# A change to a kernel

A Trainium2 kernel in raw Bass. Each change is traced through the code before it is run; then its result is given, and at the end why.

## The inputs

From the reference program:

~~~python
kernel_name = 'mk_conv_seq_d2_conv_nchw128_54ff0b'
~~~

The reference program's inputs, by name, type and shape:

~~~text
x: float32 [8, 128, 64, 64]
L0_conv_qkv_w: float32 [384, 128]
L0_conv_proj_w: float32 [128, 128]
L0_conv_attn_gn_g: float32 [128]
L0_conv_attn_gn_b: float32 [128]
L0_conv_he_dw_w: float32 [384, 1, 3, 3]
L0_conv_he_gn1_g: float32 [384]
L0_conv_he_gn1_b: float32 [384]
L0_conv_he_pw_w: float32 [384, 384]
L0_conv_he_gn2_g: float32 [384]
L0_conv_he_gn2_b: float32 [384]
L0_conv_alpha: float32 [1]
L0_conv_ffn_w1: float32 [256, 128]
L0_conv_ffn_gn1_g: float32 [256]
L0_conv_ffn_gn1_b: float32 [256]
L0_conv_ffn_w2: float32 [128, 256]
L0_conv_ffn_gn2_g: float32 [128]
L0_conv_ffn_gn2_b: float32 [128]
L1_conv_Wq: float32 [16, 128]
L1_conv_bq: float32 [16]
L1_conv_Wk: float32 [16, 128]
L1_conv_bk: float32 [16]
L1_conv_Wv: float32 [128, 128]
L1_conv_bv: float32 [128]
L1_conv_Wo: float32 [128, 128]
L1_conv_bo: float32 [128]
L1_conv_gamma: float32 [1]
~~~

## The kernel

This version passes the check below. Parts that the changes do not touch are left out, as marked.

~~~python
import concourse.bass as bass
from concourse import mybir
from contextlib import ExitStack
import numpy as np
from collections import namedtuple
B, C, H, W = 8, 128, 64, 64
N1 = H * W
HH = H // 2
N0 = HH * HH
NH, HD = 8, 16
KEEP = N0 // 2
NT = N0 // 128
PAIRS = NH // 2
R = 16
MT1 = N1 // 128
NCH = N1 // 512
TERMS = [(0, 0), (0, 1), (1, 0), (1, 1), (0, 2), (2, 0)]
KS = 16 * len(TERMS)
KA = KS + 3
# ... lines 20 to 25 stand in the diff
ON_ACT = [split() for h in range(NH)]
ON_DVE = [[[[i for i in range(4 * g, 4 * g + 4) if i not in c[g]] for g in range(2)] for c in ON_ACT[h]] for h in range(NH)]
def running(tables):
    n, upto = 0, {}
    for h in range(NH):
        for k in range(COUNTS):
            for g in range(2):
                n += len(tables[h][k][g])
                upto[h, k, g] = n
    return upto, n
ACT_UPTO, ACT_ALL = running(ON_ACT)
DVE_UPTO, DVE_ALL = running(ON_DVE)
V_AG, V_AB, V_H1G, V_H1B, V_H2G, V_H2B, V_F1G, V_F1B, V_F2G, V_F2B = 0, 1, 2, 5, 8, 11, 14, 16, 18, 19
V_BQK, V_BV, V_BO, V_ALPHA, V_GAMMA, NVEC = 20, 21, 22, 23, 24, 25
# ... lines 40 to 43 left out
GN_IND = [0, 1, 1, 4, 0]
Norm = namedtuple("Norm", "fin per at sem bank bn mv st gg gv sc sh sm")
class Chain:
# ... lines 47 to 55 left out
    def step(self):
        self.n += 1
        self.eng.sem_inc(self.sem, 1)
    def link(self, ins):
        self.did(ins)
        self.wait()
# ... lines 62 to 64 left out
def dwt_attention_kernel(nc, x, qkvT, projT, dw, pwT, w1T, w2T, qk1T, wv, woT, vec, cst, cstT, out,
                         images=B, taps=None):
    fp32, bf16, u32 = mybir.dt.float32, mybir.dt.bfloat16, mybir.dt.uint32
    ALU, ACT, AX = mybir.AluOpType, mybir.ActivationFunctionType, mybir.AxisListType
    ctx = ExitStack()
    with ctx:
# ... lines 71 to 74 left out
        scr0 = nc.dram_tensor("scr0", [2, NH, len(TERMS), HD, N0], bf16, kind="Internal").ap()
        scr1 = nc.dram_tensor("scr1", [3, 128, N0], bf16, kind="Internal").ap()
        scrL = nc.dram_tensor("scrL", [3, 128, N0], fp32, kind="Internal").ap()
        scrX = nc.dram_tensor("scrX", [B, 128, N1], fp32, kind="Internal").ap()
        scrO = nc.dram_tensor("scrO", [NH, HD, N0], fp32, kind="Internal").ap()
        scrD = nc.dram_tensor("scrD", [NH, N0], fp32, kind="Internal").ap()
# ... lines 81 to 86 left out
        w_qk1 = sb("w_qk1", [128, 32])
        w_vo = sb("w_vo", [128, 128])
        vecs = sb("vecs", [128, NVEC])
# ... lines 90 to 97 left out
        mhalf = sb("mhalf", [128, 128])
        arena = sb("arena", [128, 2 * NT, N0])
        work = sb("work", [128, 14, N0])
# ... lines 101 to 104 left out
        ON = sb("ON", [128, 4, 128])
# ... lines 106 to 108 left out
        VT = sb("VT", [128, NT, NH, HD + 1])
# ... lines 110 to 130 left out
        MK = sb("MK", [128, 2, NT], u32)
# ... lines 132 to 135 left out
        SSM = sb("SSM", [128, 128])
        RN = sb("RN", [128, 128])
# ... lines 138 to 156 left out
        def units(a, n):
            return flat[:, a * N0:(a + n) * N0]
        def places(a, n):
            return shelf[:, a * N0:(a + n) * N0]
        JA, JD = work[:, 12:14, :], work[:, 2:4, :]
# ... lines 162 to 165 left out
        JDu = JD.bitcast(u32)
        Xin, DW = places(0, 4), work[:, 4:6, :]
        SQ, RE = places(0, 2), places(0, 2).rearrange("p (k c) -> p k c", c=128)
        DN, Y = work[:, 0:3, :], work[:, 3:6, :]
        PT = places(6, 3).bitcast(bf16).rearrange("p (a n) -> p a n", a=3)
        LL, QK = places(9, 1), places(10, 2)
        w_v, w_oT = arena[:, 0, 0:128], arena[:, 0, 128:256]
        XQ, DL, GA = units(0, 4), arena[:, 4:7, :], units(7, 1)
        DL0, X1 = units(4, 1), units(12, 4)
        OC, OB = units(5, 1), units(6, 1)
        HF = units(4, 8).rearrange("p (o n) -> p o n", o=2)
        F2 = HF[:, 1, :]
        Q1 = units(8, 1)
        PT1 = units(9, 2).bitcast(bf16)[:, 0:3 * N0].rearrange("p (a n) -> p a n", a=3)
        PS = ctx.enter_context(nc.psum_tensor("PS", [128, 8, 512], fp32))
        def bank2(k):
            return PS[:, 2 * k:2 * k + 2, :].rearrange("p a n -> p (a n)")
        def sumcell(l1):
            return PS[0:1, 0, 0:1] if l1 else PS[0:1, 4, 0:1]
        def turncell(l1):
            return PS[0:24, 1, 0:128] if l1 else PS[0:24, 4, 128:256]
        def maxbank(c, k, both):
            if not both:
                return 4 if k % 2 == 0 else 7
            return 6 if c == 0 and k % 2 else 4
        def pairbanks(k, both):
            return 2 if both or k % 2 == 0 else 0
        def scores(h, i):
            return arena[:, (h % 2) * NT + i, :]
        def qp(h):
# ... lines 196 to 202 stand in the diff
        s = {n: sem("s_" + n) for n in names}
        block = ctx.enter_context(nc.Block())
        @block.sync
        def _(sp):
            def load_x(b, part):
                sp.dma_start(Xin[:, 2 * N0 * part:2 * N0 * part + 2 * N0],
                             x[bass.ds(b, 1), :, 2 * N0 * part:2 * N0 * part + 2 * N0].rearrange("a c n -> c (a n)")).then_inc(s["xin"], 16)
            def load_parts(b):
                sp.wait_ge(s["pv"], b * (NH * NT) + (NH - 1) * NT)
                for o in range(3):
                    sp.dma_start(DL[:, o, :], scrL[o]).then_inc(s["dld"], 16)
                sp.dma_start(XQ, x[bass.ds(b, 1)].rearrange("a c n -> c (a n)")).then_inc(s["xl"], 16)
            def load_head(h):
                done = s["hq%d" % (h % 3)]
                for w in range(2):
                    sp.dma_start(QK0[0:KS, h % 3, w, :], scr0[w, h].rearrange("j d n -> (j d) n")).then_inc(done, 16)
            def store_planes(n, t, made):
                sp.wait_ge(s[made], (n + 1) * 2)
                for j, pair in enumerate(TERMS):
                    for w in range(2):
                        if pair[w] == t:
                            sp.dma_start(scr0[w, :, j, :, :], PT[:, t, w * N0:w * N0 + N0]).then_inc(s["scrw"], 16)
            def load_done(b, first):
# ... lines 226 to 236 left out
                sp.dma_start(OB[rows],
                             scrD[heads].unsqueeze(1).to_broadcast([NH - 1 if first else 1, HD, N0])).then_inc(s["ol"], 16)
# ... lines 239 to 270 left out
            def slots(b, l0, l1, more=True):
# ... lines 272 to 285 left out
                for h in range(-1, NH + 1):
                    if l0 and h == NH - 1:
                        load_parts(b)
                        if more:
                            sp.wait_ge(s["dls"], (b + 1) * 48)
                            sp.sem_inc(s["free"], 1)
                            load_x(b + 1, 0)
                    if head(h):
                        sp.wait_ge(s["tpt"], b * NH + h + 1)
                        for p in range(3):
                            sp.dma_start(QK0[KS + p:KS + p + 1, h % 3, 0:1, :].rearrange("p h (i n) -> p (h i) n", n=128),
                                         TPT[8 * p:8 * p + 8, h % 2, :]).then_inc(s["qt"], 16)
# ... lines 298 to 310 left out
                    if l0 and h == NH - 1:
                        sp.wait_ge(s["xg"], (b + 1) * 4)
                        sp.sem_inc(s["free"], 1)
# ... lines 314 to 316 left out
            def between(f, n, fin, opn):
                if fin:
                    load_done(f, False)
                if opn:
                    store_planes(n, 0, "p0")
                    store_planes(n, 1, "p1")
                    store_planes(n, 2, "p2")
                    sp.wait_ge(s["vt"], (n + 1) * 2)
                    sp.sem_inc(s["free"], 1)
                    sp.wait_ge(s["scrw"], (n + 1) * 192)
                    for h in range(3):
                        load_head(h)
                if fin:
# ... lines 330 to 338 left out
                    sp.dma_start(scrX[bass.ds(f, 1)].rearrange("a c n -> c (a n)"), X1).then_inc(s["xs"], 16)
# ... lines 340 to 343 left out
            for dst, src in ((w_qkv, qkvT), (w_proj, projT), (w_dw, dw), (w_pw, pwT), (w_1, w1T), (w_2, w2T),
                             (w_qk1, qk1T), (w_v, wv), (w_oT, woT), (vecs, vec), (cons, cst), (indT, cstT)):
# ... lines 346 to 363 left out
        def _(pe):
            mm = nc.tensor.matmul
            def slots(b, l0, l1):
# ... lines 367 to 371 left out
                def score(h, i):
                    if not head(h):
                        return
                    if i >= 1 or h >= 1 and not l1:
                        pe.wait_ge(s["eva"], (b * NH + h) * NT + i)
                    elif h == 0:
                        pe.wait_ge(s["vt"], (b + 1) * 2)
                        pe.wait_ge(s["qn"], (b + 1) * 4)
                        pe.wait_ge(s["kon"], b + 1)
                        need(pe, s["q1c"], b)
                    elif h == 1:
                        pe.wait_ge(s["eva"], (b * NH + h) * NT)
# ... lines 384 to 387 left out
                    for c in range(2):
                        last = mm(PS[:, c, :], qp(h)[0:KS, 128 * i:128 * i + 128], kp(h)[0:KS, 512 * c:512 * c + 512],
                                  start=True, stop=True)
                    last.then_inc(s["S"], 1)
                def found_sum(h):
# ... lines 393 to 395 left out
                    if l1 and h + 1 < NH:
                        pe.wait_ge(s["eva"], (b * NH + h + 2) * NT)
                    elif l1:
                        pe.wait_ge(s["p"], (b * NH + h) * NT)
                    mm(sumcell(l1), FOUND[:, h % 2, :], mhalf[:, 0:1], start=True, stop=True).then_inc(s["fsum"], 1)
                def turn(h):
                    if not head(h):
                        return
                    pe.wait_ge(s["tp"], b * NH + h + 1)
                    mm(turncell(l1), TP[:, h % 2].rearrange("p a i -> p (a i)"), identb[:, :],
                       start=True, stop=True).then_inc(s["tt"], 1)
                def score_t(h, mt):
# ... lines 408 to 411 left out
                    else:
                        pe.wait_ge(s["qt"], (b * NH + h + 1) * 48)
                    for c in range(2):
                        last = mm(PS[:, c if l1 else 2 + c, :], kp(h)[0:KA, 128 * mt:128 * mt + 128], qp(h)[0:KA, 512 * c:512 * c + 512],
                                  start=True, stop=True)
                    last.then_inc(s["st"], 1)
                def weigh(h, mt):
# ... lines 419 to 423 left out
                    for q in range(4):
                        last = mm(PS[32 * q:32 * q + HD + 1, 7, 0:256], VT[:, mt, h, :],
                                  scores(h, mt)[:, 256 * q:256 * q + 256], start=(mt == 0), stop=(mt == NT - 1),
                                  tile_position=(0, 32 * q))
                    last.then_inc(s["pv"], 1)
                def maxima(c, k):
# ... lines 430 to 447 left out
                    mm(PS[:, maxbank(c, k, l0), :], QP1[0:KS, c * 512 + 128 * i:c * 512 + 128 * i + 128], KP1[0:KS, 512 * w:512 * w + 512],
                       start=True, stop=True).then_inc(s["m"], 1)
                def maxrow(c):
# ... lines 451 to 453 left out
                    mm(PS[0:12, 4, 0:128], MP[:, :, :].rearrange("p a i -> p (a i)"), identb[:, :],
                       start=True, stop=True).then_inc(s["mt"], 1)
                def l1_score(j, k):
# ... lines 457 to 461 left out
                    for t in range(2):
                        mt = 2 * k + t
                        last = mm(PS[:, pairbanks(k, l0) + t, :], KP1[0:KA, 128 * mt:128 * mt + 128], QP1[0:KA, j * 512:j * 512 + 512],
                                  start=True, stop=True)
                    last.then_inc(s["st1"], 1)
                def l1_weigh(j, k, halves=(0, 1)):
# ... lines 468 to 475 left out
                    for t in halves:
                        mt = 2 * k + t
                        for i in range(4):
                            last = mm(PS[:, 5 + i // 2, 136 * (i % 2):136 * (i % 2) + 129],
                                      P1[:, (16 * j + k) % 3, t, 128 * i:128 * i + 128], V1[:, mt, :],
                                      start=(mt == 0 and i % 2 == 0), stop=(mt == MT1 - 1), skip_group_check=True)
                    if halves[-1] == 1:
                        last.then_inc(s["pv1"], 1)
                def l1_turn(j):
# ... lines 485 to 488 left out
                    for i in range(4):
                        last = mm(PS[:, 4, 128 * i:128 * i + 128], ON[:, i, :], ident, start=True, stop=True)
                    last.then_inc(s["nt"], 1)
# ... lines 492 to 662 left out
            def between(f, n, fin, opn):
                def proj(h):
# ... lines 665 to 667 left out
                    mm(PS[:, h, :], w_proj[:, :], OC[:, 512 * h:512 * h + 512], start=True, stop=True).then_inc(s["pj"], 1)
                def group(g):
                    N = NORM[g]
# ... lines 671 to 678 left out
                    for k in range(GN_BLK[g]):
                        last = mm(PS[0:32, N.bank, 0:2], inds[:, GN_IND[g] + k, :], N.st[:, k, :], start=(k == 0),
                                  stop=(k == GN_BLK[g] - 1))
                    last.then_inc(s[N.sem + "2"], 1)
                def ungroup(g):
                    N = NORM[g]
# ... lines 685 to 688 left out
                    for k in range(GN_BLK[g]):
                        last = mm(PS[:, N.bank, 8 + 2 * k:10 + 2 * k], indT[:, GN_IND[g] + k, :], N.gg[:, :], start=True, stop=True)
                    last.then_inc(s[N.sem + "5"], 1)
                def ffn1(k):
# ... lines 693 to 699 left out
                    mm(PS[:, k % 4, :], w_1[:, 128 * o:128 * o + 128], X1[:, 512 * ch:512 * ch + 512],
                       start=True, stop=True).then_inc(s["f1"], 1)
                def ffn2(ch):
                    if not fin:
                        return
                    pe.wait_ge(s["ge"], f * 8 + 2 * (ch // 2) + 2)
                    if ch >= 4:
                        pe.wait_ge(s["f2c"], f * 8 + ch - 3)
                    for o in range(2):
                        last = mm(PS[:, ch % 4, :], w_2[:, o, :], HF[:, o, 512 * ch:512 * ch + 512], start=(o == 0), stop=(o == 1))
                    last.then_inc(s["f2"], 1)
                def qk1():
                    if not fin:
                        return
# ... lines 714 to 727 stand in the diff
                        last = mm(PS[:, 2 + k % 2, 128 * m:128 * m + 128], X1[:, 128 * mt:128 * mt + 128], w_vo[:, :],
                                  start=True, stop=True)
                    last.then_inc(s["v1p"], 1)
                def qk0(i):
                    if not opn:
                        return
                    g, h = divmod(i, 2)
                    if i == 0:
                        pe.wait_ge(s["ll"], n + 1)
                        need(pe, s["qn"], n * 4)
                        if fin:
                            pe.wait_ge(s["y1"], f * NCH + 2)
                    else:
                        pe.wait_ge(s["sq"], n * 4 + i)
                    if i == 1:
                        pe.wait_ge(s["vt"], n * 2 + 1)
                    mm(PS[:, 4, :], w_qkv[:, 128 * g:128 * g + 128], LL[:, 512 * h:512 * h + 512], start=True, stop=True)\
                        .then_inc(s["qk"], 1)
                def squares():
                    if not opn:
                        return
                    pe.wait_ge(s["sq"], n * 4 + 4)
                    for nt in range(NT):
                        for g in range(2):
                            k = nt * 2 + g
                            last = mm(PS[:, 4, 8 * k:8 * k + 8], SQ[:, g * N0 + nt * 128:g * N0 + nt * 128 + 128], headind,
                                      start=True, stop=True)
                    last.then_inc(s["ss"], 1)
                def values0(h):
                    if not opn:
                        return
                    pe.wait_ge(s["ll"], n + 1)
                    if h == 0:
                        pe.wait_ge(s["sq"], n * 4 + 1)
                    else:
                        pe.wait_ge(s["ssm"], n + 1)
                    for m in range(4):
                        mt = 4 * h + m
                        last = mm(PS[:, 4, m * 128:m * 128 + 128], LL[:, mt * 128:mt * 128 + 128], w_qkv[:, 256:384],
                                  start=True, stop=True)
                    last.then_inc(s["v"], 1)
                def spread(i):
# ... lines 770 to 772 left out
                    if i == 0:
                        pe.wait_ge(s["re"], n + 1)
                        pe.wait_ge(s["vt"], n * 2 + 2)
                    else:
                        pe.wait_ge(s["qn"], n * 4 + i)
                    for m in range(4):
                        nt = 4 * h + m
                        last = mm(PS[:, 4, m * 128:m * 128 + 128], RE[:, nt * 2 + g, :], ident, start=True, stop=True)
                    last.then_inc(s["rb"], 1)
                def conv(k, h, row):
                    if not opn:
                        return
                    if row == 0:
                        pe.wait_ge(s["pad"], n * 3 + k + 1)
                        if k >= 1:
                            pe.wait_ge(s["ye"], n * (2 * NPE) + 2 * (k - 1) + h + 1)
                    for t in range(3):
                        last = mm(PS[:, 5 + h, :].rearrange("p (y x) -> p y x", x=HH), diag[:, 9 * k + 3 * row + t, :],
                                  PAD[:, k, 16 * h + row:16 * h + row + 16, t:t + HH],
                                  start=(row == 0 and t == 0), stop=(row == 2 and t == 2))
                    if row == 2:
                        last.then_inc(s["cv"], 1)
                def points(o, h):
# ... lines 796 to 802 left out
                    for k in range(3):
                        last = mm(PS[:, 5 + h, :], w_pw[:, k, 128 * o:128 * o + 128], Y[:, k, 512 * h:512 * h + 512],
                                  start=(k == 0), stop=(k == 2))
                    last.then_inc(s["pw"], 1)
# ... lines 807 to 845 left out
                ffn2(2)
                ffn2(3)
                ffn2(4)
                group(1)
                ffn2(5)
                ungroup(1)
                spread(2)
                ffn2(6)
                spread(3)
                ffn2(7)
                points(0, 0)
                group(4)
                points(0, 1)
                ungroup(4)
                points(1, 0)
                points(1, 1)
                points(2, 0)
                values1(0)
                points(2, 1)
                qk1()
                group(2)
                values1(1)
                values1(2)
                ungroup(2)
                values1(3)
                values1(4)
                values1(5)
                values1(6)
                values1(7)
            pe.wait_ge(s["w"], 16 * 12)
            mm(PS[:, 0, 0:128], w_v[:, :], w_oT[:, :], start=True, stop=True)
            mm(PS[:, 1, 0:1], w_oT[:, :], vecs[:, V_BV:V_BV + 1], start=True, stop=True).then_inc(s["wvo"], 1)
            pe.wait_ge(s["dset"], DSET)
            pe.wait_ge(s["dgl"], NPE)
            between(0, 0, False, True)
            slots(0, True, False)
            with pe.Fori(1, images - 1) as b:
# ... lines 883 to 889 left out
        def _(act):
            A = nc.scalar.activation
            def slots(b, l0, l1):
# ... lines 893 to 897 left out
                def evict(h, i):
# ... lines 899 to 905 left out
                    act.wait_ge(s["S"], (b * NH + h) * NT + i + 1)
                    A(scores(h, i), bank2(0), ACT.Copy, scale=0.25, accum_out=SUM[:, h % 2, i:i + 1]).then_inc(s["eva"], 1)
                def count(h, k, i):
# ... lines 909 to 913 left out
                    if m >= 2:
                        act.wait_ge(s["ca"], b * ACT_ALL + m - 1)
                    A(JKA[:, m % 2, :], scores(h, i), ACT.Sign, scale=-1.0, bias=T[:, h % 2, i:i + 1],
                      accum_out=CA[:, h % 2, i:i + 1]).then_inc(s["ca"], 1)
                def turned(h):
                    if not head(h):
                        return
                    act.wait_ge(s["tt"], b * NH + h + 1)
                    A(TPT[:, h % 2, :], turncell(l1), ACT.Copy).then_inc(s["tpt"], 1)
                def expo(h, mt):
                    if not head(h):
                        return
                    G = (b * NH + h) * NT + mt
# ... lines 927 to 929 left out
                    A(JA[:, mt % 2, :], bank2(0 if l1 else 1), ACT.Exp, scale=0.25).then_inc(s["e"], 1)
                def l1_exp(j, k):
# ... lines 932 to 936 left out
                    A(P1[:, (16 * j + k) % 3, :, :].rearrange("p t n -> p (t n)"), PS[:, u:u + 2, :].rearrange("p a n -> p (a n)"),
                      ACT.Exp, scale=0.25).then_inc(s["e1"], 1)
                def maxrow(c):
# ... lines 940 to 943 left out
                    A(MPT[:, :], PS[0:12, 4, 0:128], ACT.Copy).then_inc(s["mpt"], 1)
# ... lines 945 to 1067 left out
            def between(f, n, fin, opn):
                def band0():
# ... lines 1070 to 1072 left out
                    A(DL0, PS[:, 0:2, :].rearrange("p a n -> p (a n)"), ACT.Identity, scale=SC[:, 0:1], bias=SH[:, 0:1])\
                        .then_inc(s["dll"], 1)
                def ffn1(k):
# ... lines 1076 to 1079 left out
                    A(HF[:, o, 512 * ch:512 * ch + 512], PS[:, k % 4, :], ACT.Copy).then_inc(s["hc"], 1)
                def gelu(i):
# ... lines 1082 to 1085 left out
                    v = HF[:, o, N0 * q:N0 * q + N0]
                    A(v, v, ACT.Gelu, scale=SC[:, o:o + 1], bias=SH[:, o:o + 1]).then_inc(s["ge"], 1)
                def ffn2(ch):
                    if not fin:
                        return
                    act.wait_ge(s["f2"], f * 8 + ch + 1)
                    A(F2[:, 512 * ch:512 * ch + 512], PS[:, ch % 4, :], ACT.Copy).then_inc(s["f2c"], 1)
                def norm2(q):
                    if not fin:
                        return
                    act.wait_ge(s["gs"], f * 3 + 3)
                    v = F2[:, N0 * q:N0 * q + N0]
                    A(v, v, ACT.Identity, scale=SC[:, 0:1], bias=SH[:, 0:1]).then_inc(s["f2n"], 1)
                def qk1():
# ... lines 1100 to 1106 stand in the diff
                    if t == 0:
                        act.wait_ge(s["q1c"], f + 1)
                        A(PT1[:, 0, :], Q1, ACT.Copy).then_inc(s["p10"], 1)
                    else:
                        act.wait_ge(s["r11"], f + 1)
                        A(PT1[:, 1, :], Q1, ACT.Copy).then_inc(s["p11"], 1)
                def values1(k):
                    if not fin:
                        return
                    act.wait_ge(s["v1p"], f * 8 + k + 1)
                    A(V1[:, 4 * k:4 * k + 4, 0:128], PS[:, 2 + k % 2, :].rearrange("p (m c) -> p m c", c=128), ACT.Copy)\
                        .then_inc(s["v1c"], 1)
                def qk0(i):
                    if not opn:
# ... lines 1121 to 1123 left out
                    act.wait_ge(s["qk"], n * 4 + i + 1)
                    A(QK[:, 512 * i:512 * i + 512], PS[:, 4, :], ACT.Copy).then_inc(s["qkc"], 1)
                def square(i):
                    if not opn:
                        return
                    if i == 0:
                        act.wait_ge(s["pad"], (n + 1) * 3)
                    act.wait_ge(s["qk"], n * 4 + i + 1)
                    act.wait_ge(s["qkc"], n * 4 + i + 1)
                    A(SQ[:, 512 * i:512 * i + 512], PS[:, 4, :], ACT.Square).then_inc(s["sq"], 1)
                def values0(h):
# ... lines 1135 to 1137 left out
                    A(VT[:, 4 * h:4 * h + 4, :, 0:HD], PS[:, 4, :].rearrange("p (m h d) -> p m h d", h=NH, d=HD), ACT.Copy)\
                        .then_inc(s["vt"], 1)
                def part0(t, g):
# ... lines 1141 to 1144 left out
                    else:
                        act.wait_ge(s["r1"], n * 2 + g + 1)
                    A(PT[:, t, N0 * g:N0 * g + N0], QK[:, N0 * g:N0 * g + N0], ACT.Copy).then_inc(s["p%d" % t], 1)
                def conv(k, h):
                    if not opn:
                        return
                    if k == 0 and h == 0:
                        act.wait_ge(s["pad"], (n + 1) * 3)
                    act.wait_ge(s["cv"], n * (2 * NPE) + 2 * k + h + 1)
                    act.wait_ge(s["bc"], n * 6 + 2 * k + h + 1)
                    A(Y[:, k, 512 * h:512 * h + 512], PS[:, 5 + h, :], ACT.Copy).then_inc(s["ye"], 1)
                def silu(k):
# ... lines 1157 to 1163 left out
                    A(Y[:, k, :], Y[:, k, :], ACT.Silu, scale=SCH[:, k:k + 1], bias=SHH[:, k:k + 1]).then_inc(s["si"], 1)
                def points(o, h):
# ... lines 1166 to 1171 left out
                    A(DN[:, o, 512 * h:512 * h + 512], PS[:, 5 + h, :], ACT.Copy).then_inc(s["de"], 1)
                def band(o):
# ... lines 1174 to 1177 left out
                    A(DN[:, o, :], DN[:, o, :], ACT.Identity, scale=SCH[:, o:o + 1], bias=SHH[:, o:o + 1]).then_inc(s["dn"], 1)
# ... lines 1179 to 1222 left out
                silu(0)
                silu(1)
                silu(2)
                ffn2(6)
                ffn2(7)
                part0(0, 1)
                points(0, 0)
                part0(1, 0)
                points(0, 1)
                part0(1, 1)
                norm2(0)
                norm2(1)
                points(1, 0)
                norm2(2)
                norm2(3)
                points(1, 1)
                values1(0)
                points(2, 0)
                points(2, 1)
                qk1()
                part1(0)
                values1(1)
                values1(2)
                part1(1)
                values1(3)
                band(0)
                values1(4)
                values1(5)
                band(1)
                values1(6)
                band(2)
                values1(7)
            act.wait_ge(s["wvo"], 1)
            A(w_vo[:, :], PS[:, 0, 0:128], ACT.Copy).then_inc(s["ws"], 1)
            act.wait_ge(s["dset"], DSET)
            between(0, 0, False, True)
# ... lines 1259 to 1267 left out
        def _(dve):
            V = nc.vector
            def slots(b, l0, l1):
# ... lines 1271 to 1278 left out
                def counted(h, k, g):
                    if ON_ACT[h][k][g]:
                        dve.wait_ge(s["ca"], b * ACT_ALL + ACT_UPTO[h, k, g])
                    if ON_DVE[h][k][g]:
                        dve.wait_ge(s["cd"], b * DVE_ALL + DVE_UPTO[h, k, g])
                def centre(h, g):
                    if not head(h):
                        return
                    dve.wait_ge(s["eva"], (b * NH + h) * NT + 4 * g + 4)
                    V.tensor_scalar(T[:, h % 2, cols(g)], SUM[:, h % 2, cols(g)], 1.0 / N0, None, ALU.mult).then_inc(s["t"], 1)
                def update(h, k, g):
# ... lines 1290 to 1293 left out
                    if ON_ACT[h][k][g]:
                        V.scalar_tensor_tensor(t, CA[:, h % 2, cols(g)], -0.5 / GAIN[k], t, ALU.mult, ALU.add).then_inc(s["t"], 1)
                    else:
                        cp.link(V.scalar_tensor_tensor(t, CD[:, h % 2, cols(g)], 1.0 / GAIN[k], t, ALU.mult, ALU.add))
                        V.tensor_scalar(t, t, -KEEP / GAIN[k], None, ALU.add).then_inc(s["t"], 1)
                def count(h, k, i):
# ... lines 1300 to 1304 left out
                    if m >= 2:
                        dve.wait_ge(s["cd"], b * DVE_ALL + m - 1)
                    V.tensor_scalar(JKD[:, m % 2, :], scores(h, i), T[:, h % 2, i:i + 1], None, ALU.is_ge, ALU.add,
                                    accum_out=CD[:, h % 2, i:i + 1]).then_inc(s["cd"], 1)
                def excess(h, g):
# ... lines 1310 to 1313 left out
                    cp.link(V.tensor_scalar(e, CA[:, h % 2, cols(g)], -0.5, 0.25, ALU.mult, ALU.add))
                    cp.did(V.tensor_scalar(FL[:, h % 2, cols(g)].bitcast(u32), e.bitcast(u32), 0x80000000, 0x3FFFFFFF,
# ... lines 1316 to 1328 left out
                def flip(h, i):
# ... lines 1330 to 1333 left out
                    cp.did(V.tensor_scalar(JDu[:, c, :], JDu[:, c, :], FL[:, h % 2, i:i + 1].bitcast(u32), None, ALU.bitwise_xor))
# ... lines 1335 to 1342 left out
                def match(h):
# ... lines 1344 to 1346 left out
                    m8u = M8[:, c].rearrange("p i j -> p i j").bitcast(u32)
                    cp.wait()
                    cp.did(V.tensor_scalar(AE[:, c, :].bitcast(u32), EC[:, c, :].bitcast(u32), 0x7FFFFFFF, None, ALU.bitwise_and))
                    cp.link(V.tensor_tensor(m8u, m8u, FL[:, c, :].bitcast(u32).unsqueeze(2).to_broadcast([128, NT, 8]), ALU.bitwise_xor))
                    cp.did(V.tensor_tensor(OH[:, c], AE[:, c, :].unsqueeze(2).to_broadcast([128, NT, 8]),
                                           window.unsqueeze(1).to_broadcast([128, NT, 8]), ALU.subtract))
                    cp.link(V.tensor_tensor(PM[:, c, :, 1:8], M8[:, c, :, 0:7], M8[:, c, :, 1:8], ALU.add))
                    cp.link(V.tensor_tensor(OH[:, c], OH[:, c], OH[:, c], ALU.mult))
                    cp.link(V.tensor_scalar(OH[:, c], OH[:, c], 0.25, None, ALU.is_lt))
                    V.tensor_reduce(FOUND[:, c, :], OH[:, c], AX.XY, ALU.add).then_inc(s["fnd"], 1)
                def middle(h):
# ... lines 1358 to 1360 left out
                    cp.link(V.tensor_tensor(PM[:, c, :, 1:8], PM[:, c, :, 1:8], OH[:, c, :, 1:8], ALU.mult))
                    cp.link(V.tensor_reduce(TS[:, c, :], PM[:, c, :, 1:8], AX.X, ALU.add))
                    cp.did(V.scalar_tensor_tensor(TF[:, c, :], TS[:, c, :], 0.5, T[:, c, :], ALU.mult, ALU.add))
                def bisect(h):
# ... lines 1365 to 1367 left out
                    with dve.Fori(0, BISECT):
                        V.tensor_tensor(TN[:, :], LO[:, :], HI[:, :], ALU.add)
                        dve.drain()
                        V.tensor_scalar(TN[:, :], TN[:, :], 0.5, None, ALU.mult)
                        dve.drain()
                        for i in range(NT):
                            V.tensor_scalar(JD[:, i % 2, :], scores(h, i), TN[:, i:i + 1], None, ALU.is_ge, ALU.add,
# ... lines 1375 to 1388 left out
                    V.tensor_tensor(TN[:, :], LO[:, :], TN[:, :], ALU.add)
                    dve.drain()
                    V.tensor_scalar(TF[:, h % 2, :], TN[:, :], 0.5, None, ALU.mult)
                    dve.drain()
                def threshold(h):
# ... lines 1394 to 1397 left out
                    cp.link(V.tensor_scalar(FOUNDI[:, :], sumcell(l1), -2.0, None, ALU.mult))
                    found = dve.value_load(FOUNDI[0:1, 0:1], min_val=0, max_val=N0)
                    with dve.If(found < N0):
                        bisect(h)
                    cp.link(V.tensor_scalar(TP[:, c, 0, :], TF[:, c, :], -4.0, None, ALU.mult))
                    cp.link(V.scalar_tensor_tensor(TR[:, c, :], TF[:, c, :], -4.0, TP[:, c, 0, :], ALU.mult, ALU.subtract))
                    cp.link(V.tensor_copy(TP[:, c, 1, :], TR[:, c, :]))
                    V.tensor_tensor(TP[:, c, 2, :], TR[:, c, :], TP[:, c, 1, :], ALU.subtract).then_inc(s["tp"], 1)
                def mask(h, mt):
# ... lines 1407 to 1409 left out
                    V.scalar_tensor_tensor(scores(h, mt), bank2(0 if l1 else 1), 0.0, JA[:, mt % 2, :], ALU.is_ge, ALU.mult)\
# ... lines 1411 to 1414 left out
                def mix(h, t):
# ... lines 1416 to 1421 left out
                    elif t == "s":
                        cp.wait(made["a"])
                        cp.did(V.tensor_tensor(D[0], D[0], D[2], ALU.add))
# ... lines 1425 to 1427 left out
                    elif t == 2:
                        cp.wait(made[0])
                        cp.did(V.scalar_tensor_tensor(GA, GA, -1.0, D[1], ALU.mult, ALU.subtract))
# ... lines 1431 to 1433 left out
                    else:
                        cp.wait(made[1])
                        cp.did(V.tensor_tensor(D[0], D[0], D[1], ALU.add))
                    made[t] = cp.n
                def base(h, k):
# ... lines 1439 to 1444 left out
                    cp.did(V.scalar_tensor_tensor(v, v, 1.2, g.rearrange("p (y x) -> p y x", x=HH), ALU.mult, ALU.add))
                    made["b%d" % k] = cp.n
                def based(h):
# ... lines 1448 to 1450 left out
                    dve.sem_inc(s["xg"], 4)
# ... lines 1452 to 1474 left out
                def parts(c):
# ... lines 1476 to 1479 left out
                    cp.link(V.tensor_reduce(MM[:, :], MX[:, c % 2], AX.X, ALU.max))
                    cp.link(V.tensor_scalar(MP[:, 0, :], MM[:, :], -1.0, None, ALU.mult))
                    cp.link(V.scalar_tensor_tensor(MR[:, :], MM[:, :], -1.0, MP[:, 0, :], ALU.mult, ALU.subtract))
                    cp.link(V.tensor_copy(MP[:, 1, :], MR[:, :]))
                    V.tensor_tensor(MP[:, 2, :], MR[:, :], MP[:, 1, :], ALU.subtract).then_inc(s["mp"], 1)
                def l1_norm(j):
# ... lines 1486 to 1490 left out
                    cp.link(V.reciprocal(RD[:, :].rearrange("p (k i) -> p k i", i=2), o[:, :, :, 128]))
                    cp.link(V.tensor_scalar(RD[:, :], RD[:, :], vecs[:, V_GAMMA:V_GAMMA + 1], None, ALU.mult))
                    for k in range(2):
                        last = V.tensor_tensor(ON[:, 2 * k:2 * k + 2, :], o[:, k, :, 0:128],
                                               RD[:, 2 * k:2 * k + 2].unsqueeze(2).to_broadcast([128, 2, 128]), ALU.mult)
                    last.then_inc(s["on"], 1)
                def l1_out(j):
# ... lines 1498 to 1502 left out
                    V.scalar_tensor_tensor(YO[:, j % 2, :], PS[:, 4, :], gbo[:, 0:1], XR[:, j % 2, :],
                                           ALU.add, ALU.add).then_inc(s["y1"], 1)
# ... lines 1505 to 1720 left out
            def between(f, n, fin, opn):
# ... lines 1722 to 1726 left out
                def heads_out():
# ... lines 1728 to 1730 left out
                    V.tensor_tensor(OC, OC, OB, ALU.mult).then_inc(s["oc"], 1)
# ... lines 1732 to 1737 left out
                def moments(g):
                    N = NORM[g]
# ... lines 1740 to 1747 left out
                    ch.link(V.tensor_tensor(N.st[:, 0:nb, 1], N.mv[:, 0:nb, 0], N.mv[:, 0:nb, 0], ALU.mult))
                    ch.link(V.tensor_tensor(N.st[:, 0:nb, 1], N.st[:, 0:nb, 1], N.mv[:, 0:nb, 1], ALU.add))
                    V.tensor_copy(N.st[:, 0:nb, 0], N.mv[:, 0:nb, 0]).then_inc(s[N.sem + "1"], 1)
                def variance(g):
                    N = NORM[g]
# ... lines 1753 to 1756 left out
                    ch.link(V.tensor_scalar(N.gg[:, :], PS[0:32, N.bank, 0:2], 1.0 / GN_CH[g], None, ALU.mult))
                    ch.link(V.tensor_tensor(N.gv[:, 0:1], N.gg[:, 0:1], N.gg[:, 0:1], ALU.mult))
                    ch.link(V.tensor_tensor(N.gv[:, 0:1], N.gg[:, 1:2], N.gv[:, 0:1], ALU.subtract))
                    V.tensor_scalar(N.gv[:, 0:1], N.gv[:, 0:1], 0.0, 1e-6, ALU.max, ALU.add).then_inc(s[N.sem + "3"], 1)
                def scales(g):
                    N = NORM[g]
# ... lines 1763 to 1768 left out
                    ch.link(V.tensor_tensor(N.sc[:, 0:nb], bc[:, :, 1], vecs[:, GN_G[g]:GN_G[g] + nb], ALU.mult))
                    ch.link(V.tensor_tensor(N.sm[:, 0:nb], bc[:, :, 0], N.sc[:, 0:nb], ALU.mult))
                    V.tensor_tensor(N.sh[:, 0:nb], vecs[:, GN_B[g]:GN_B[g] + nb], N.sm[:, 0:nb], ALU.subtract)\
                        .then_inc(s["gs" if N.fin else "hs"], 1)
                def add0(k):
# ... lines 1774 to 1777 left out
                    V.tensor_tensor(pixels(X1, k), pixels(XQ, k), DL0.rearrange("p (y x) -> p y x", x=HH), ALU.add).then_inc(s["x1"], 1)
# ... lines 1779 to 1791 left out
                def add2(q):
                    if not fin:
                        return
                    dve.wait_ge(s["f2n"], f * 4 + q + 1)
                    v = X1[:, N0 * q:N0 * q + N0]
                    V.tensor_tensor(v, v, F2[:, N0 * q:N0 * q + N0], ALU.add).then_inc(s["x2"], 1)
                def part1(t):
                    if not fin:
                        return
                    if t == 1:
                        dve.wait_ge(s["p10"], f + 1)
                        V.tensor_tensor(Q1, Q1, PT1[:, 0, :], ALU.subtract).then_inc(s["r11"], 1)
                    else:
                        dve.wait_ge(s["p11"], f + 1)
                        V.tensor_tensor(PT1[:, 2, :], Q1, PT1[:, 1, :], ALU.subtract).then_inc(s["p12"], 1)
                def clamp():
                    if not opn:
# ... lines 1809 to 1814 stand in the diff
                    dve.wait_ge(s["rb"], n * 4 + i + 1)
                    dve.wait_ge(s["qkc"], n * 4 + i + 1)
                    v = QK[:, 512 * i:512 * i + 512]
                    V.tensor_tensor(v, v, PS[:, 4, :], ALU.mult).then_inc(s["qn"], 1)
                def part0(t, g):
                    if not opn:
                        return
                    v = QK[:, N0 * g:N0 * g + N0]
                    if t == 1:
                        dve.wait_ge(s["p0"], n * 2 + g + 1)
                        V.tensor_tensor(v, v, PT[:, 0, N0 * g:N0 * g + N0], ALU.subtract).then_inc(s["r1"], 1)
                    else:
                        dve.wait_ge(s["p1"], n * 2 + g + 1)
                        V.tensor_tensor(PT[:, 2, N0 * g:N0 * g + N0], v, PT[:, 1, N0 * g:N0 * g + N0], ALU.subtract)\
                            .then_inc(s["p2"], 1)
                def taps(k, t):
# ... lines 1831 to 1835 left out
                    if t == 0:
                        dve.wait_ge(s["pad"], (n + 1) * 3)
                        ch.did(V.tensor_scalar(o, v, w, None, ALU.mult))
                    else:
                        ch.wait(tap[k])
                        ch.did(V.scalar_tensor_tensor(o, v, w, o, ALU.mult, ALU.add))
                    tap[k] = ch.n
                    if t == 8:
                        ch.wait()
                        dve.sem_inc(s["dc%d" % k], 1)
                def conv(k, h):
# ... lines 1847 to 1853 left out
                    if k == 2 and h == 1:
                        dve.wait_ge(s["bc"], (n + 1) * 6)
                        ch.step()
                        mark["bh"] = ch.n
                def points(o, h):
# ... lines 1859 to 1862 left out
                    if o == 2 and h == 1:
                        dve.wait_ge(s["bw"], (n + 1) * 6)
                        ch.step()
                        mark["bh"] = ch.n
                taps(2, 0)
                taps(2, 1)
                taps(1, 0)
                taps(2, 2)
                heads_out()
                taps(1, 1)
                proj(0)
                proj(1)
                moments(0)
                variance(0)
                taps(2, 3)
                scales(0)
                taps(1, 2)
                add0(0)
# ... lines 1881 to 1886 stand in the diff
                ffn1(0)
                ffn1(1)
                taps(1, 4)
                ffn1(2)
                ffn1(3)
                ffn1(4)
                taps(1, 5)
                ffn1(5)
                ffn1(6)
                conv(0, 0)
                ffn1(7)
                ffn1(8)
                ffn1(9)
                ffn1(10)
# ... lines 1901 to 1963 left out
            ch.did(V.memset(mhalf[:, :], -0.5))
            ch.did(V.memset(V1[:, :, 128:129], 1.0))
            for name, n in (("pv1", 3), ("e1", 1), ("mr", 1), ("on", 1), ("mt", 1), ("mpt", 1), ("mq", 48), ("nt", 1), ("y1", 2),
                            ("out0", 16), ("out1", 16)):
                dve.sem_inc(s[name], n)
            dve.wait_ge(s["w"], 16 * 12)
            ch.did(V.tensor_copy(identb[:, :], ident))
            ch.did(V.tensor_scalar(w_dw[:, :], w_dw[:, :], 0.5, None, ALU.mult))
            ch.did(V.tensor_scalar(w_qkv[:, :], w_qkv[:, :], 0.5, None, ALU.mult))
            for c, n in ((V_AG, 2), (V_F2G, 2), (V_H2G, 6)):
                ch.did(V.tensor_scalar(vecs[:, c:c + n], vecs[:, c:c + n], 0.1, None, ALU.mult))
            ch.wait()
            ch.did(V.tensor_scalar(vecs[:, V_H2G:V_H2G + 6], vecs[:, V_H2G:V_H2G + 6], vecs[:, V_ALPHA:V_ALPHA + 1], None, ALU.mult))
            dve.wait_ge(s["ws"], 1)
            ch.link(V.tensor_tensor(gbo[:, :], PS[:, 1, 0:1], vecs[:, V_BO:V_BO + 1], ALU.add))
            ch.link(V.tensor_tensor(gbo[:, :], gbo[:, :], vecs[:, V_GAMMA:V_GAMMA + 1], ALU.mult))
# ... lines 1980 to 1990 left out
        def _(pool):
            G = nc.gpsimd
            TT = G.tensor_tensor
            def power(f, n, fin, opn, g):
                N = NORM[g]
# ... lines 1996 to 1998 left out
                TT(N.gg[:, 1:2], N.gv[:, 0:1], mhalf[0:32, 0:1], ALU.pow).then_inc(s[N.sem + "4"], 1)
            def between(f, n, fin, opn):
                pool.sem_clear(s["pimg"])
# ... lines 2002 to 2005 left out
                def pairs(k):
# ... lines 2007 to 2009 left out
                    if k == 0:
                        pool.wait_ge(s["xin"], (n + 1) * 32)
                        if fin:
                            pool.wait_ge(s["ca"], (f + 1) * ACT_ALL)
                            pool.wait_ge(s["cd"], (f + 1) * DVE_ALL)
                        TT(square(DW[:, 0, :]), x1, x2, ALU.add).then_inc(s["pimg"], 1)
                    elif k == 1:
                        pool.wait_ge(s["pimg"], 1)
                        TT(x1, x2, x1, ALU.subtract).then_inc(s["pimg"], 1)
                    elif k == 2:
                        TT(square(DW[:, 1, :]), x3, x4, ALU.add).then_inc(s["pimg"], 1)
                    else:
                        pool.wait_ge(s["pimg"], 3)
                        TT(x3, x4, x3, ALU.subtract).then_inc(s["pimg"], 1)
                def bands(k):
# ... lines 2025 to 2027 left out
                    if k == 0:
                        pool.wait_ge(s["pimg"], 4)
                        if fin:
                            pool.wait_ge(s["st"], (f * NH + NH - 1) * NT)
                        TT(LL, DW[:, 0, :], DW[:, 1, :], ALU.add).then_inc(s["ll"], 1)
                        return
                    o = PAD[:, k - 1, 1:HH + 1, 1:HH + 1]
                    if k == 1:
                        need(pool, s["cv"], n * (2 * NPE))
                        need(pool, s["bc"], n * 6)
                        last = TT(o, square(DW[:, 1, :]), square(DW[:, 0, :]), ALU.subtract)
                    elif k == 2:
                        last = TT(o, d2, d3, ALU.add)
# ... lines 2041 to 2055 stand in the diff
                    if not opn:
                        return
                    pool.wait_ge(s["p2"], (n + 1) * 2)
                    pool.wait_ge(s["vt"], (n + 1) * 2)
                    pool.sem_inc(s["pimg"], 1)
                    G.memset(QK0[KS:KA, :, 1, :], 1.0).then_inc(s["kon"], 1)
                pairs(0)
                pairs(1)
                pairs(2)
                pairs(3)
                bands(0)
                bands(1)
# ... lines 2068 to 2074 stand in the diff
                power(f, n, fin, opn, 4)
                key_ones()
                power(f, n, fin, opn, 2)
            pool.wait_ge(s["dset"], DSET)
            for k in range(NPE):
                TT(diag[:, 9 * k:9 * k + 9, :], ident.unsqueeze(1).to_broadcast([128, 9, 128]),
                   w_dw[:, 9 * k:9 * k + 9].unsqueeze(2).to_broadcast([128, 9, 128]), ALU.mult).then_inc(s["dgl"], 1)
            between(0, 0, False, True)
            with pool.Fori(1, images - 1) as b:
                between(b - 1, b, True, True)
            between(images - 2, images - 1, True, True)
            between(images - 1, images, True, False)
DSET = 15
OUTS = (NH - 1) * 128 + 64
# ... lines 2089 to 2128 left out
~~~

## The check

Each version is built for the chip and then run in the instruction-level simulator with its race detector on. The run must end, and the outputs must be finite and agree with the reference within bounds. A version can fail by a data race, a semaphore race, a deadlock, NaN or inf, wrong values, a read of memory that it has not written, or a refusal by the build. The simulator fills memory that was never written with NaN and refuses most reads of bytes that still belong to an earlier tile. The race detector takes semaphore waits and drains, with what follows from them, as order. Queue order serves between TensorE's matmuls and transposes, except in the row-tile case below; on another engine it does not order a compute instruction's write after an earlier compute instruction's read, whatever the distance. It also counts as data races, when nothing orders them, two engines on one PSUM bank and 32-partition quadrant, reads included; two matmuls from different row tiles of one tiling mode into one bank and quadrant; and two Pool instructions in which different Q7 cores both read or both write the same 16 partitions, the cores being counted from each operand's start partition. A wait on an engine's compute instruction covers its earlier compute instructions. Most reads of SBUF or PSUM bytes last written under another tensor's name are refused, padding included.

## Change 1, to the kernel above

~~~diff
--- before.py
+++ after.py
@@ -20,6 +20,7 @@
 COUNTS = 4
 BISECT = 32
 NPE = 1
+ROOT = 0.338444 * 2.0 ** -64
 GAIN = [6266.0, 9500.0, 14000.0]
 def split():
     return [[[0, 1, 2, 3], [4, 5, 6, 7]], [[0, 1, 2, 3], [4, 5, 6, 7]], [[0, 1, 2, 3], []], [[0, 1, 2, 3], [4, 5, 6, 7]]]
@@ -196,7 +197,7 @@
             return QK0[:, h % 3, 0, :]
         def kp(h):
             return QK0[:, h % 3, 1, :]
-        names = """w ws wvo xin ll pad qk sq qkc ss ssm re rb p0 r1 p1 p2 scrw hq0 hq1 hq2 v vt S eva t ca cd tp tt tpt qt
+        names = """rn w ws wvo xin ll pad qk sq qkc ss ssm re rb p0 r1 p1 p2 scrw hq0 hq1 hq2 v vt S eva t ca cd tp tt tpt qt
           st e p pv o od rd odr ol oc pj fnd fsum dll cv pw x1 dgl f1 hc ge f2 f2c f2n x2 xs q1 q1c p10 r11 p11 p12
           scrw1 qp1 v1p v1c m mr mp mt mpt mq st1 e1 pv1 on nt xr0 xr1 y1 out0 out1 dset dimg dpr pimg g1 g2 g3 g4
           g5 gs u1 u2 u3 u4 u5 hs qn ye si de dn bc bw xg xl dld dls kon dc1 dc2 free""".split()
@@ -714,14 +715,16 @@
                     pe.wait_ge(s["x2"], (f + 1) * 4)
                     for j in range(4):
                         for h in range(2):
-                            last = mm(PS[32 * j:32 * j + 32, h, :], w_qk1[:, :], X1[:, j * N0 + 512 * h:j * N0 + 512 * h + 512],
+                            last = mm(PS[32 * j:32 * j + 32, 2 + h, :], w_qk1[:, :], X1[:, j * N0 + 512 * h:j * N0 + 512 * h + 512],
                                       start=True, stop=True, tile_position=(0, 32 * j))
                     last.then_inc(s["q1"], 1)
                 def values1(k):
                     if not fin:
                         return
                     pe.wait_ge(s["x2"], f * 4 + k // 2 + 1)
-                    if k >= 2:
+                    if k < 2:
+                        pe.wait_ge(s["q1c"], f + 1)
+                    else:
                         pe.wait_ge(s["v1c"], f * 8 + k - 1)
                     for m in range(4):
                         mt = 4 * k + m
@@ -1100,7 +1103,7 @@
                     if not fin:
                         return
                     act.wait_ge(s["q1"], f + 1)
-                    A(Q1, PS[:, 0:2, :].rearrange("p a n -> p (a n)"), ACT.Identity, bias=vecs[:, V_BQK:V_BQK + 1]).then_inc(s["q1c"], 1)
+                    A(Q1, PS[:, 2:4, :].rearrange("p a n -> p (a n)"), ACT.Identity, bias=vecs[:, V_BQK:V_BQK + 1]).then_inc(s["q1c"], 1)
                 def part1(t):
                     if not fin:
                         return
@@ -1809,6 +1812,18 @@
                         return
                     dve.wait_ge(s["ss"], n + 1)
                     V.tensor_scalar(SSM[:, :], PS[:, 4, 0:128], 1e-24, None, ALU.max).then_inc(s["ssm"], 1)
+                def norms():
+                    if not opn:
+                        return
+                    dve.wait_ge(s["ssm"], n + 1)
+                    y, t = RN[:, :], JA[:, 1, 0:128]
+                    ch.link(V.tensor_scalar(y.bitcast(u32), SSM[:, :].bitcast(u32), 1, 0x7FFFFFFF, ALU.logical_shift_right, ALU.bitwise_xor))
+                    ch.link(V.tensor_scalar(y, y, ROOT, None, ALU.mult))
+                    for step in range(3):
+                        ch.link(V.tensor_tensor(t, y, y, ALU.mult))
+                        ch.link(V.scalar_tensor_tensor(t, t, -0.5, SSM[:, :], ALU.mult, ALU.mult))
+                        ch.link(V.scalar_tensor_tensor(y, t, 1.5, y, ALU.add, ALU.mult))
+                    dve.sem_inc(s["rn"], 1)
                 def normal(i):
                     if not opn:
                         return
@@ -1881,6 +1896,7 @@
                 add0(1)
                 add0(2)
                 clamp()
+                norms()
                 add0(3)
                 taps(1, 3)
                 taps(2, 4)
@@ -2041,15 +2057,10 @@
                     else:
                         last = TT(o, d3, d2, ALU.subtract)
                     last.then_inc(s["pad"], 1)
-                def norms():
-                    if not opn:
-                        return
-                    pool.wait_ge(s["ssm"], n + 1)
-                    TT(RN[:, :], SSM[:, :], mhalf[:, :], ALU.pow).then_inc(s["pimg"], 1)
                 def repeat():
                     if not opn:
                         return
-                    pool.wait_ge(s["pimg"], 5)
+                    pool.wait_ge(s["rn"], n + 1)
                     G.tensor_copy(RE.rearrange("p k (h d) -> p (k h) d", d=HD),
                                   RN[:, :].unsqueeze(2).to_broadcast([128, 128, HD])).then_inc(s["re"], 1)
                 def key_ones():
@@ -2068,7 +2079,6 @@
                 bands(2)
                 bands(3)
                 power(f, n, fin, opn, 0)
-                norms()
                 repeat()
                 power(f, n, fin, opn, 3)
                 power(f, n, fin, opn, 1)
~~~

### Trace

1. The hunks in order.
- A constant `ROOT` is added.
- Semaphore `rn` is added.
- PE `qk1` moves its output from banks 0 and 1 to banks 2 and 3.
- PE `values1(k)` gains, for k < 2, a wait on `q1c` at f + 1.
- ACT `qk1` now reads `PS[:, 2:4, :]`.
- DVE gains `norms()`, which reads `SSM`, writes `RN` and `JA[:, 1, 0:128]`, and increments `rn`.
- The call to it is placed after `clamp()`.
- Pool loses its `norms`, and `repeat` waits on `rn` instead of `pimg` at 5.
- The Pool call is removed.

2. Is `ROOT` right for the bit trick? For 1.0 the bits are 0x3F800000. Shifted by one they give 0x1FC00000, and the xor gives 0x603FFFFF, about 1.5 * 2^65. Times 0.338444 * 2^-64 this is 1.015. For the clamp's floor 1e-24 (0x179ABE15) the xor gives about 0x7432A0F5, 1.395 * 2^105, and the product is about 1.04e12 against 1e12. Each step computes t = -0.5 * y * y * x, then y = (t + 1.5) * y, which is Newton's step. A start 3.5 % off goes to about 2e-3, 5e-6, then rounding. The values are sound.

3. Are these operands legal? The first instruction has a shift and an xor, both raw-bit, on u32 views in SBUF. The Trainium skill, on DVE scalar operands, says that shifts and xor are exact on the 32-bit lane and that an immediate there is a raw pattern. `excess` already uses a u32 `tensor_scalar` with integer immediates. The rest is fp32 in SBUF, with at most two tensor inputs, both on 128 partitions from partition 0. No refusal is visible.

4. Is the chain inside `norms` ordered on DVE? Queue order does not cover a read after a write, but each instruction goes through `ch.link`, which is `did` then `wait`. The first read of `SSM` is covered by `dve.wait_ge(s["ssm"], n + 1)`. `dve.sem_inc(s["rn"], 1)` follows the last link's wait, so `RN` has landed when `rn` rises.

5. Who else holds `JA[:, 1]`, that is `work[:, 13, 0:128]`? Other printed between-views of `work` end before unit 12, if `shelf` is flattened `work`; its definition is left out, as are those of `JKA` and the target of `taps`. The earlier `JA` accesses are ACT `expo` writes and DVE `mask` reads of the last slot. Heads' `weigh` matmuls depend on the masked scores, and PE reaches `squares` only after them. `clamp` waits on `ss` from `squares`, so the mask reads precede `norms` by a semaphore path; the exact wait in `weigh` is left out. The next ACT writes there come after `centre`'s `t`, later on DVE. No race is visible.

6. Does `RN` get overwritten while Pool still reads it? `repeat(n)` increments `re`, PE `spread` waits `re`, DVE `normal` waits `rb`. DVE thus passes that point before the next image's `norms`. And `RE` shares bytes with `SQ`: the removed `ssm` wait ordered Pool behind the PE reads in `squares`. Now `rn` comes after `ssm`, which comes after `ss`, so that order survives.

7. Which `pimg` counts change? `pairs` brings it to 4, and the next printed wait is `pool.wait_ge(s["pimg"], 4)` in `bands(0)`. The old fifth increment served only `repeat`'s wait at 5, which is gone too. `key_ones` adds one with no printed wait behind it. Nothing printed still needs the missing increment.

8. Now the banks. `qk1` writes column tiles 0, 32, 64, 96 of banks 2 and 3. ACT reads the same pair, so writer and reader agree. `values1(k)` writes bank 2 + k % 2, so k = 0 and bank 2, k = 1 and bank 3 now share with `qk1`. The new wait is evidently meant to keep `values1(0)` and `values1(1)` off these banks until ACT has drained `Q1`. That presumes `qk1` comes first on PE.

9. Does it come first? The printed PE order at the end of `between` is `points(2, 0)`, `values1(0)`, `points(2, 1)`, `qk1()`, `group(2)`, `values1(1)`. No hunk moves a call. So `values1(0)` stands before `qk1()` in one in-order instruction stream.

10. Run it.
- `between(0, 0, False, True)`: fin is False, so `values1` and `qk1` return at once. No trouble there.
- First loop trip, b = 1, `between(0, 1, True, True)`: f = 0. PE reaches `values1(0)`, waits `x2` >= 1, then `q1c` >= 1.
- The printed incrementer of `q1c` is ACT's `A(Q1, PS[:, 2:4, :] ...).then_inc(s["q1c"], 1)`, behind `act.wait_ge(s["q1"], f + 1)`, that is `q1` >= 1.
- `q1` is raised by `last.then_inc(s["q1"], 1)` in PE `qk1`, which stands after `values1(0)` on PE.
- PE therefore waits on ACT, and ACT on a later PE instruction.
- ACT is held even sooner: its own order is `values1(0)`, `points(2, 0)`, `points(2, 1)`, `qk1()`, and ACT `values1(0)` waits `v1p` >= 1 from PE's blocked `values1(0)`.

11. Could `q1c` start above zero? The printed preset list (`pv1`, `e1`, `mr`, `on`, `mt`, `mpt`, `mq`, `nt`, `y1`, `out0`, `out1`) does not name it. `need(pe, s["q1c"], b)` in `score` and `part1(0)`'s wait at f + 1 fit one increment per image from zero. Lines 807 to 845 of PE and 1980 to 1990 are left out, but a second `qk1` call per image would upset the f + 1 counts of `q1` and `q1c`. Step 8's worry about a bank overlap is thus never reached: the wait closes it by stopping everything.

12. Other engines: DVE needs PE results such as later `pw`, `u2` and the next scores; Pool needs DVE's moments. Neither raises `q1c`, so nothing releases the cycle.

13. Weighing: the Newton replacement on DVE and the `rn` handover hold on the printed lines. The circular wait between `values1(0)` and `qk1` is certain on every schedule, from the first trip with fin set. The forecast is a deadlock, met before any output can be compared.

Verdict before the run: it deadlocks (chance of passing: 3 in 100).

### Result

The version deadlocked.

~~~text
DeadlockException: Deadlock detected!
simulate(): machine quiescent with 24 timeline(s) still parked — deadlock:
  Core 0: PE waits for ACT, ACT waits for PE.
  The program has branches, so an instruction said to be still to come may never run.
  Core 0: PE is stuck at I-2162 (Matmult, kernel.py:731): s_q1c (Sem160) is 0 and must be >= 1. ACT I-13081 (Activation, kernel.py:1106) would add 1, but comes 7 instructions after I-13069, where ACT is stuck; 2 more instructions would add to it.
  Core 0: ACT is stuck at I-13069 (Activation, kernel.py:1120): s_v1p (Sem167) is 0 and must be >= 1. PE I-2165 (Matmult, kernel.py:731) would add 1, b
~~~

## Trying a fix

Steps 9 and 10 already name this cycle. PE is stuck at line 731 in `values1(0)` with `s_q1c` at 0, and ACT at line 1120 with `s_v1p` at 0; the message is cut there. `values1(0)` must precede `qk1`, so `qk1` needs the wait, on `v1c`; only `values1(1)` needs `q1c`.

~~~diff
--- before.py
+++ after.py
@@ -714,4 +714,5 @@
                         return
                     pe.wait_ge(s["x2"], (f + 1) * 4)
+                    pe.wait_ge(s["v1c"], f * 8 + 1)
                     for j in range(4):
                         for h in range(2):
@@ -723,7 +724,7 @@
                         return
                     pe.wait_ge(s["x2"], f * 4 + k // 2 + 1)
-                    if k < 2:
+                    if k == 1:
                         pe.wait_ge(s["q1c"], f + 1)
-                    else:
+                    elif k >= 2:
                         pe.wait_ge(s["v1c"], f * 8 + k - 1)
                     for m in range(4):
~~~

ACT copies `values1(0)` before its own `qk1`, so the new wait on `v1c` at f * 8 + 1 can be met and frees bank 2. `values1(1)` then waits for `q1c`, which also guards bank 2 for `values1(2)` through PE order. Banks 2 and 3 were drained of `ffn2` before `x2`. The remaining risk is a fault the deadlock hid, in left-out users of `JA` or in the Newton chain; it looks small. Chance of passing: 87 in 100.

The patched version passed the check.

The run confirms that waiting on `v1c` in `qk1` and on `q1c` from `values1(1)` cures the deadlock; it proves nothing for a chip, where the patched version was not run. The new banks and the Newton chain stay. The cause says "`values1(0)` must precede `qk1`"; only the printed call order puts it first, and nothing printed requires that.

## Why change 1 failed

The deciding rule, read from the printed call order and the message, is that a wait cannot be met by an increment that depends on an instruction queued behind that wait. Before the change `values1(0)` had no `q1c` wait, and needed none, because `qk1` used banks 0 and 1. A chip would hang too: both engines wait on semaphores that only blocked instructions raise.

The trace in hindsight. Step 9 decided it by reading the printed call order, and step 10 ran the first trip with f = 0, including ACT's earlier stop on `v1p`. One figure in step 2 is too small: its own floor case, 1.04e12 against 1e12, starts about 4 % off, not 3.5 %. Three Newton steps still take that to rounding, so its conclusion stands. Recounting gives step 2's 0x603FFFFF and 0x7432A0F5 again.

Step 10's loop trip rested on PE's left-out loop body, step 5 on the left-out definitions of `shelf` and `JKA`, target of `taps` and wait in `weigh`, and step 7 on printed `pimg` waits only. The result settles that `q1c` starts at 0, the doubt of step 11. The patched version's pass bears out step 7, since it runs without the fifth `pimg` increment, and shows that the Newton steps meet the check.

To carry over. When a buffer move adds a wait on another engine's semaphore, follow the chain that raises it and check that no instruction of the chain is queued behind the waiter, or behind another wait that the waiter holds up. If one is, either reorder the calls on both engines or let the later user of the buffer do the waiting.
